# Language adapter repacked as two batches per 128 partitions: weights, bias, ones row, PSUM layout and the tail matmuls

A Trainium2 kernel in raw Bass, reviewed for correctness before it was run.

## The reference

~~~python
import numpy as np
import jax
import jax.numpy as jnp
def _softmax(x, axis=-1):
    return jax.nn.softmax(x, axis=axis)
def _gelu(x):
    return jax.nn.gelu(x, approximate=True)
def _silu(x):
    return jax.nn.silu(x)
def _sigmoid(x):
    return jax.nn.sigmoid(x)
def _layernorm(x, axis=-1, eps=1e-05):
    m = jnp.mean(x, axis=axis, keepdims=True)
    v = jnp.var(x, axis=axis, keepdims=True)
    return (x - m) / jnp.sqrt(v + eps)
def _scatter_add(tgt, idx, src, axis=0):
    return tgt.at[idx].add(src)
def _segment_sum(src, seg, n):
    return jax.ops.segment_sum(src, seg, n)
kernel_name = 'mk_cond_resid_d2_seqx_r8_168db9'
def setup_inputs(seed: int=0):
    np.random.seed(seed)
    _w = jnp.asarray
    def _rec_inputs():
        import jax
        import jax.numpy as jnp
        _rk = jax.random.key(seed)
        x = -0.0005207 + 1.001 * jax.random.normal(jax.random.fold_in(_rk, 1), (16, 128, 128), jnp.float32)
        _lenS = 128 - jax.random.randint(jax.random.fold_in(_rk, 7), (16,), 0, max(1, 128 // 4) + 1, jnp.int32)
        _lenS2 = 128 - jax.random.randint(jax.random.fold_in(_rk, 8), (16,), 0, max(1, 128 // 4) + 1, jnp.int32)
        fside_Bx8_0 = jax.random.uniform(jax.random.fold_in(_rk, 11), (16, 8), jnp.float32, 0.0, 0.556406)
        condB_sharedgateprob = jax.random.uniform(jax.random.fold_in(_rk, 12), (16,), jnp.float32, 0.0, 0.794948)
        itok_B_0_8 = jax.random.randint(jax.random.fold_in(_rk, 13), (16,), 0, 9, jnp.int32)
        return (x, fside_Bx8_0, condB_sharedgateprob, itok_B_0_8)
    x, fside_Bx8_0, condB_sharedgateprob, itok_B_0_8 = _rec_inputs()
    def _L0_cond_setup():
        import jax, jax.numpy as jnp
        import numpy as np
        E, B, S, D, F = (8, 2, 128, 128, 512)
        key = jax.random.key(seed)
        ks = jax.random.split(key, 9)
        sc_d = 1.0 / np.sqrt(D)
        sc_f = 1.0 / np.sqrt(F)
        hidden_states = jax.random.normal(ks[0], (B, S, D), dtype=jnp.float32)
        gating_probs = jax.nn.softmax(jax.random.normal(ks[1], (B, E), dtype=jnp.float32), axis=-1)
        shared_gate_prob = jax.nn.sigmoid(jax.random.normal(ks[2], (B, 1), dtype=jnp.float32))
        Wg = jax.random.normal(ks[3], (E, D, F), dtype=jnp.float32) * sc_d
        Wu = jax.random.normal(ks[4], (E, D, F), dtype=jnp.float32) * sc_d
        Wd = jax.random.normal(ks[5], (E, F, D), dtype=jnp.float32) * sc_f
        Sg = jax.random.normal(ks[6], (D, F), dtype=jnp.float32) * sc_d
        Su = jax.random.normal(ks[7], (D, F), dtype=jnp.float32) * sc_d
        Sd = jax.random.normal(ks[8], (F, D), dtype=jnp.float32) * sc_f
        return {'hidden_states': hidden_states, 'gating_probs': gating_probs, 'shared_gate_prob': shared_gate_prob, 'Wg': Wg, 'Wu': Wu, 'Wd': Wd, 'Sg': Sg, 'Su': Su, 'Sd': Sd}
    _L0_cond_all = _L0_cond_setup()
    _L0_cond_in = {k: v for k, v in _L0_cond_all.items() if k in ('Wg', 'Wu', 'Wd', 'Sg', 'Su', 'Sd')}
    del _L0_cond_all
    def _L1_cond_setup():
        import jax, jax.numpy as jnp
        import numpy as np
        LN_EPS = 1e-05
        key = jax.random.key(seed)
        ks = jax.random.split(key, 8)
        B, S, H, A, L = (32, 256, 128, 32, 10)
        return {'hidden_states': jax.random.normal(ks[0], (B, S, H), dtype=jnp.float32), 'language_ids': jax.random.randint(ks[1], (B,), 0, L, dtype=jnp.int64), 'W1': jax.random.normal(ks[2], (L, H, A), dtype=jnp.float32) * (1.0 / np.sqrt(H)), 'b1': jnp.zeros((L, A), dtype=jnp.float32), 'W2': jax.random.normal(ks[3], (L, A, H), dtype=jnp.float32) * (1.0 / np.sqrt(A)), 'b2': jnp.zeros((L, H), dtype=jnp.float32), 'gamma': jnp.ones((L, H), dtype=jnp.float32), 'beta': jnp.zeros((L, H), dtype=jnp.float32)}
    _L1_cond_all = _L1_cond_setup()
    _L1_cond_in = {k: v for k, v in _L1_cond_all.items() if k in ('W1', 'b1', 'W2', 'b2', 'gamma', 'beta')}
    del _L1_cond_all
    return {'x': x, 'fside_Bx8_0': fside_Bx8_0, 'condB_sharedgateprob': condB_sharedgateprob, 'itok_B_0_8': itok_B_0_8, 'L0_cond_Wg': _L0_cond_in['Wg'], 'L0_cond_Wu': _L0_cond_in['Wu'], 'L0_cond_Wd': _L0_cond_in['Wd'], 'L0_cond_Sg': _L0_cond_in['Sg'], 'L0_cond_Su': _L0_cond_in['Su'], 'L0_cond_Sd': _L0_cond_in['Sd'], 'L1_cond_W1': _L1_cond_in['W1'], 'L1_cond_b1': _L1_cond_in['b1'], 'L1_cond_W2': _L1_cond_in['W2'], 'L1_cond_b2': _L1_cond_in['b2'], 'L1_cond_gamma': _L1_cond_in['gamma'], 'L1_cond_beta': _L1_cond_in['beta']}
def reference(x, fside_Bx8_0, condB_sharedgateprob, itok_B_0_8, L0_cond_Wg, L0_cond_Wu, L0_cond_Wd, L0_cond_Sg, L0_cond_Su, L0_cond_Sd, L1_cond_W1, L1_cond_b1, L1_cond_W2, L1_cond_b2, L1_cond_gamma, L1_cond_beta):
    import jax
    import jax.numpy as jnp
    def _L0_cond_ref(hidden_states, gating_probs, shared_gate_prob, Wg, Wu, Wd, Sg, Su, Sd):
        import jax, jax.numpy as jnp
        import numpy as np
        E, B, S, D, F = (8, 2, 128, 128, 512)
        h = hidden_states
        g = jnp.einsum('bsd,edf->ebsf', h, Wg)
        u = jnp.einsum('bsd,edf->ebsf', h, Wu)
        expert_outs = jnp.einsum('ebsf,efd->ebsd', jax.nn.silu(g) * u, Wd)
        expert_output = jnp.einsum('be,ebsd->bsd', gating_probs, expert_outs)
        shared = jnp.einsum('bsf,fd->bsd', jax.nn.silu(h @ Sg) * (h @ Su), Sd)
        sg = shared_gate_prob[:, :, None]
        return (1.0 - sg) * expert_output + sg * shared
    def _L1_cond_ref(hidden_states, language_ids, W1, b1, W2, b2, gamma, beta):
        import jax, jax.numpy as jnp
        import numpy as np
        LN_EPS = 1e-05
        w1 = W1[language_ids]
        w2 = W2[language_ids]
        h = jnp.einsum('bsh,bha->bsa', hidden_states, w1) + b1[language_ids][:, None, :]
        h = jax.nn.relu(h)
        adapted = jnp.einsum('bsa,bah->bsh', h, w2) + b2[language_ids][:, None, :]
        x = hidden_states + adapted
        mean = jnp.mean(x, axis=-1, keepdims=True)
        var = jnp.mean(jnp.square(x - mean), axis=-1, keepdims=True)
        normed = (x - mean) * jax.lax.rsqrt(var + LN_EPS)
        return normed * gamma[language_ids][:, None, :] + beta[language_ids][:, None, :]
    x = x + _L0_cond_ref(x, fside_Bx8_0, condB_sharedgateprob[:, None], L0_cond_Wg, L0_cond_Wu, L0_cond_Wd, L0_cond_Sg, L0_cond_Su, L0_cond_Sd)
    x = x + _L1_cond_ref(x, itok_B_0_8, L1_cond_W1, L1_cond_b1, L1_cond_W2, L1_cond_b2, L1_cond_gamma, L1_cond_beta)
    return x
_drawn_inputs = setup_inputs
def setup_inputs(seed=0):
    import zlib
    import numpy as np
    out = dict(_drawn_inputs(seed))
    spreads = {'L1_cond_b1': (0.0, 0.296),
     'L1_cond_b2': (0.0, 0.1),
     'L1_cond_gamma': (1.0, 0.2),
     'L1_cond_beta': (0.0, 0.1)}
    factors = {}
    for name, (base, spread) in spreads.items():
        noise = np.random.default_rng([zlib.crc32(name.encode()), seed]).standard_normal(out[name].shape)
        drawn = base * np.exp(spread * noise) if base else spread * noise
        out[name] = jnp.asarray(drawn.astype(out[name].dtype))
    for name, factor in factors.items():
        out[name] = (out[name] * factor).astype(out[name].dtype)
    return out
~~~

## The kernel before

This version passed the check below.

~~~python
from contextlib import ExitStack
import concourse.bass as bass
from concourse import mybir
P = 128
B, S, D = 16, 128, 128
NE, F = 9, 512
CHUNKS = F // P
TILES = 4
BATCHES = B // TILES
N = BATCHES * S
A = 32
LANGS = 10
LAG = 3
LN_EPS = 1e-5
WARM_UP = 9
W_COLS = 3 * F
GX_SLOTS = 3
W_SCALE = 64.0
X_SCALE = 8.0
H_SCALE = 32.0
HIDDEN_RESCALE = H_SCALE / (W_SCALE * X_SCALE)
OUT_RESCALE = 1.0 / (W_SCALE * H_SCALE)
F32 = mybir.dt.float32
F16 = mybir.dt.float16
I32 = mybir.dt.int32
ALU = mybir.AluOpType
ACT = mybir.ActivationFunctionType
GROUPS = [(t, e) for e in range(NE) for t in (0, 1)] + [(2, e) for e in range(NE)] + [(3, e) for e in range(NE)]
STEPS = [(t, e, f) for t, e in GROUPS for f in range(CHUNKS)]
LAST = len(STEPS) - 1
DOWN_STEP = {t: max(n for n, (u, _, _) in enumerate(STEPS) if u == t) + LAG for t in range(TILES)}
JOB_AT = [DOWN_STEP[0] + 1, DOWN_STEP[0] + 21, DOWN_STEP[2] + 1]
GX_AT = {}
for g in range(2, len(GROUPS)):
    for q in range(BATCHES):
        GX_AT.setdefault(max(CHUNKS * (g - 1) - 1 + q, 0), []).append((g, q))
GX_AT[1] = [(1, 0), (1, 1)]
GX_AT[2] = [(1, 2), (1, 3)]
W_AT = {2 * CHUNKS * e + s: (e + 1, third) for e in range(NE - 1) for third, s in enumerate((2, 4, 6))}
def build(nc, xT, weights, gates, language, w1, w2b2, b1, affine, out):
    with ExitStack() as ctx:
        def sb(name, shape, dt):
            return ctx.enter_context(nc.sbuf_tensor(name, shape, dt))
        def bank(name):
            return ctx.enter_context(nc.psum_tensor(name, [P, N], F32))
        def sem(name):
            return ctx.enter_context(nc.semaphore(name))
        x_full = sb("x_full", [P, TILES * N], F32)
        x_hi = sb("x_hi", [P, TILES * N], F16)
        x_lo = sb("x_lo", [P, TILES * N], F16)
        gx_hi = sb("gx_hi", [P, GX_SLOTS * N], F16)
        gx_lo = sb("gx_lo", [P, GX_SLOTS * N], F16)
        w_full = sb("w_full", [P, NE * W_COLS], F32)
        w_hi = sb("w_hi", [P, NE * W_COLS], F16)
        w_lo = sb("w_lo", [P, NE * W_COLS], F16)
        warm = sb("warm", [P, F], F16)
        gates_in = sb("gates_in", [P, B * NE], F32)
        rest = sb("rest", [P, B], F32)
        coef = sb("coef", [P, NE * B], F32)
        silu = sb("silu", [P, 2 * N], F32)
        hidden = sb("hidden", [P, 2 * N], F32)
        h_hi = sb("h_hi", [P, CHUNKS * N], F16)
        h_lo = sb("h_lo", [P, CHUNKS * N], F16)
        ident = sb("ident", [P, P], F32)
        ids = sb("ids", [1, B], I32)
        w1_sb = sb("w1_sb", [P, BATCHES * A], F32)
        w2b2_sb = sb("w2b2_sb", [A + 1, BATCHES * D], F32)
        b1_sb = sb("b1_sb", [A, BATCHES], F32)
        affine_sb = sb("affine_sb", [P, B * 2 * D], F32)
        x2T = sb("x2T", [P, N], F32)
        adapt_h = sb("adapt_h", [A + 1, N], F32)
        x2 = sb("x2", [P, N], F32)
        x2_beta = sb("x2_beta", [P, N], F32)
        y = sb("y", [P, N], F32)
        scaled = sb("scaled", [P, N], F32)
        result = sb("result", [P, TILES * N], F32)
        stats = sb("stats", [P, BATCHES * 6], F32)
        mean_sum = sb("mean_sum", [P, BATCHES], F32)
        mean_diff = sb("mean_diff", [P, BATCHES], F32)
        dev_sum = sb("dev_sum", [P, BATCHES], F32)
        between = sb("between", [P, BATCHES], F32)
        mean = sb("mean", [P, BATCHES], F32)
        var_eps = sb("var_eps", [P, BATCHES], F32)
        rstd = sb("rstd", [P, BATCHES], F32)
        minus_half = sb("minus_half", [P, BATCHES], F32)
        gate_ps = [bank("gate_ps0"), bank("gate_ps1")]
        up_ps = [bank("up_ps0"), bank("up_ps1")]
        moe_ps = [bank("moe_ps0"), bank("moe_ps1")]
        adapt_ps = bank("adapt_ps")
        x2_ps = bank("x2_ps")
        back_ps = adapt_ps
        last_tile = TILES - 1
        last_moe_ps = moe_ps[last_tile % 2]
        tail_in_ps = [adapt_ps, moe_ps[0], x2_ps, last_moe_ps]
        tail_y_ps = gate_ps + up_ps
        gates_loaded = sem("gates_loaded")
        ids_loaded = sem("ids_loaded")
        x_loaded = [sem(f"x_loaded{t}") for t in range(TILES)]
        w0_loaded = [sem(f"w0_loaded{i}") for i in range(3)]
        w_loaded = [sem(f"w_loaded{e}") for e in range(1, NE)]
        adapter_loaded = sem("adapter_loaded")
        affine_loaded = sem("affine_loaded")
        stored = sem("stored")
        warm_ready = sem("warm_ready")
        coef_ready = sem("coef_ready")
        rest_ready = sem("rest_ready")
        x_hi_ready = sem("x_hi_ready")
        x_lo_ready = sem("x_lo_ready")
        x_rest_hi_ready = sem("x_rest_hi_ready")
        x_rest_ready = sem("x_rest_ready")
        w_hi_ready = sem("w_hi_ready")
        w_lo_ready = sem("w_lo_ready")
        gx_hi_ready = sem("gx_hi_ready")
        gx_lo_ready = sem("gx_lo_ready")
        gate_done = sem("gate_done")
        up_done = sem("up_done")
        down_done = sem("down_done")
        silu_ready = sem("silu_ready")
        hidden_ready = sem("hidden_ready")
        h_hi_ready = sem("h_hi_ready")
        h_lo_ready = sem("h_lo_ready")
        ident_zeroed = sem("ident_zeroed")
        consts_ready = sem("consts_ready")
        ones_ready = sem("ones_ready")
        x2T_ready = sem("x2T_ready")
        adapt_done = sem("adapt_done")
        x2_transposed = sem("x2_transposed")
        adapt_h_ready = sem("adapt_h_ready")
        x2_ready = sem("x2_ready")
        back_done = sem("back_done")
        y_ready = sem("y_ready")
        stats_ready = sem("stats_ready")
        halves_ready = sem("halves_ready")
        between_ready = sem("between_ready")
        mean_ready = sem("mean_ready")
        var_eps_ready = sem("var_eps_ready")
        rstd_ready = sem("rstd_ready")
        x2_beta_ready = sem("x2_beta_ready")
        scaled_ready = sem("scaled_ready")
        result_ready = sem("result_ready")
        def cols(tensor, index, width, rows=P):
            return tensor[0:rows, index * width:(index + 1) * width]
        def expert_w(tensor, e, third, f):
            return cols(tensor, (e * 3 + third) * CHUNKS + f, P)
        def gx_part(tensor, g, q):
            return cols(tensor, (g % GX_SLOTS) * BATCHES + q, S)
        gx_order = [(0, q) for q in range(BATCHES)] + [gq for n in sorted(GX_AT) for gq in GX_AT[n]]
        gx_count = {gq: i + 1 for i, gq in enumerate(gx_order)}
        block = ctx.enter_context(nc.Block())
        @block.sync
        def _(sp):
            sp.dma_start(cols(x_full, 0, N), xT[0]).then_inc(x_loaded[0], 16)
            for third in range(2):
                sp.dma_start(cols(w_full, third, F), weights[0, :, third * F:(third + 1) * F]).then_inc(w0_loaded[third], 16)
            sp.dma_start(cols(x_full, 1, N), xT[1]).then_inc(x_loaded[1], 16)
            sp.dma_start(cols(w_full, 2, F), weights[0, :, 2 * F:]).then_inc(w0_loaded[2], 16)
            for e in range(1, NE):
                sp.dma_start(cols(w_full, e, W_COLS), weights[e]).then_inc(w_loaded[e - 1], 16)
                if e in (2, 3):
                    sp.dma_start(cols(x_full, e, N), xT[e]).then_inc(x_loaded[e], 16)
            sp.wait_ge(ids_loaded, 16)
            def load_adapter(t):
                for q in range(BATCHES):
                    lang = sp.value_load(ids[0:1, t * BATCHES + q:t * BATCHES + q + 1], min_val=0, max_val=LANGS - 1)
                    one = bass.ds(lang, 1)
                    sp.dma_start(cols(w1_sb, q, A), w1[one].rearrange("l h a -> (l h) a")).then_inc(adapter_loaded, 16)
                    sp.dma_start(cols(w2b2_sb, q, D, A + 1),
                                 w2b2[one].rearrange("l a h -> (l a) h")).then_inc(adapter_loaded, 16)
                    sp.dma_start(b1_sb[:, q:q + 1], b1[one].rearrange("l a o -> (l a) o")).then_inc(adapter_loaded, 16)
            load_adapter(0)
            for b in range(B):
                lang = sp.value_load(ids[0:1, b:b + 1], min_val=0, max_val=LANGS - 1)
                sp.dma_start(cols(affine_sb, b, 2 * D),
                             affine[bass.ds(lang, 1)].to_broadcast([P, 2 * D])).then_inc(affine_loaded, 16)
            for t in range(TILES - 1):
                sp.wait_ge(back_done, t + 1)
                load_adapter(t + 1)
                sp.wait_ge(result_ready, BATCHES * (t + 1))
                sp.dma_start(out[t].rearrange("s b h -> s (b h)"), cols(result, t, N)).then_inc(stored, 16)
            sp.wait_ge(result_ready, BATCHES * last_tile + BATCHES // 2)
            sp.dma_start(out[last_tile, :, 0:BATCHES // 2].rearrange("s b h -> s (b h)"),
                         cols(result, 2 * last_tile, N // 2)).then_inc(stored, 16)
            sp.wait_ge(stored, 16 * (TILES - 1 + 2))
        @block.tensor
        def _(pe):
            def gate(n):
                t, e, f = STEPS[n]
                hi, lo, psum = expert_w(w_hi, e, 0, f), expert_w(w_lo, e, 0, f), gate_ps[n % 2][:, :]
                if f == 0 and t == 0:
                    pe.wait_ge(w_hi_ready, 3 * e + 1)
                if n > 1:
                    pe.wait_ge(silu_ready, n - 1)
                if n == 0:
                    pe.wait_ge(x_hi_ready, 1)
                nc.tensor.matmul(psum, hi, cols(x_hi, t, N), start=True, stop=False)
                if n == 0:
                    pe.wait_ge(x_lo_ready, 1)
                nc.tensor.matmul(psum, hi, cols(x_lo, t, N), start=False, stop=False)
                if f == 0 and t == 0:
                    pe.wait_ge(w_lo_ready, 3 * e + 1)
                nc.tensor.matmul(psum, lo, cols(x_hi, t, N), start=False, stop=True).then_inc(gate_done, 1)
            def up(n):
                t, e, f = STEPS[n]
                g = n // CHUNKS
                hi, lo, psum = expert_w(w_hi, e, 1, f), expert_w(w_lo, e, 1, f), up_ps[n % 2][:, :]
                if f == 0 and t == 0:
                    pe.wait_ge(w_hi_ready, 3 * e + 2)
                if f == 0:
                    pe.wait_ge(gx_hi_ready, gx_count[g, BATCHES - 1])
                if n > 1:
                    pe.wait_ge(hidden_ready, n - 1)
                nc.tensor.matmul(psum, hi, cols(gx_hi, g % GX_SLOTS, N), start=True, stop=False)
                if f == 0:
                    pe.wait_ge(gx_lo_ready, gx_count[g, BATCHES - 1])
                nc.tensor.matmul(psum, hi, cols(gx_lo, g % GX_SLOTS, N), start=False, stop=False)
                if f == 0 and t == 0:
                    pe.wait_ge(w_lo_ready, 3 * e + 2)
                nc.tensor.matmul(psum, lo, cols(gx_hi, g % GX_SLOTS, N), start=False, stop=True).then_inc(up_done, 1)
            def down(n):
                t, e, f = STEPS[n]
                hi, lo, psum = expert_w(w_hi, e, 2, f), expert_w(w_lo, e, 2, f), moe_ps[t % 2][:, :]
                if f == 0 and t == 0:
                    pe.wait_ge(w_lo_ready, 3 * e + 3)
                if f == 0 and e == 0 and t > 1:
                    pe.wait_ge(x2T_ready, t - 1)
                start, stop = e == 0 and f == 0, e == NE - 1 and f == CHUNKS - 1
                pe.wait_ge(h_hi_ready, n + 1)
                nc.tensor.matmul(psum, hi, cols(h_hi, f, N), start=start, stop=False)
                nc.tensor.matmul(psum, lo, cols(h_hi, f, N), start=False, stop=False)
                pe.wait_ge(h_lo_ready, n + 1)
                nc.tensor.matmul(psum, hi, cols(h_lo, f, N), start=False, stop=stop).then_inc(down_done, 1)
            def adapter_in(t):
                pe.wait_ge(x2T_ready, t + 1)
                pe.wait_ge(adapter_loaded, 16 * 3 * BATCHES * (t + 1))
                if t > 0:
                    pe.wait_ge(y_ready, BATCHES * t)
                    pe.wait_ge(x2_ready, t)
                for q in range(BATCHES):
                    last = nc.tensor.matmul(cols(adapt_ps, q, S, A), cols(w1_sb, q, A), cols(x2T, q, S),
                                            start=True, stop=True)
                last.then_inc(adapt_done, 1)
                pe.wait_ge(consts_ready, 1)
                for q in range(BATCHES):
                    last = nc.tensor.transpose(cols(x2_ps, q, S), cols(x2T, q, S), ident[:, :])
                last.then_inc(x2_transposed, 1)
            def adapter_back(t):
                pe.wait_ge(adapt_h_ready, BATCHES * (t + 1))
                for q in range(BATCHES):
                    last = nc.tensor.matmul(cols(back_ps, q, S), cols(adapt_h, q, S, A + 1),
                                            cols(w2b2_sb, q, D, A + 1), start=True, stop=True)
                last.then_inc(back_done, 1)
            pe.wait_ge(warm_ready, 1)
            for _ in range(WARM_UP):
                nc.tensor.matmul(moe_ps[0][:, :], warm[:, 0:P], warm[:, :], start=True, stop=True)
            gate(0)
            gate(1)
            for n in range(LAST + 1):
                t, e, f = STEPS[n]
                if f == 0 and n < 2 * CHUNKS * NE and t == 1 and e == 0 or f == 0 and n >= 2 * CHUNKS * NE and e == 0:
                    pe.wait_ge(x_rest_ready, t)
                if n > 1:
                    gate(n)
                up(n)
                if n >= LAG:
                    down(n - LAG)
                for job, at in enumerate(JOB_AT):
                    if n == at + 1:
                        adapter_in(job)
                    if n == at + 4:
                        adapter_back(job)
            for n in range(LAST + 1 - LAG, LAST + 1):
                down(n)
            pe.wait_ge(adapter_loaded, 16 * 3 * BATCHES * TILES)
            for q in range(BATCHES):
                pe.wait_ge(x2T_ready, last_tile + q + 1)
                nc.tensor.matmul(tail_in_ps[q][0:A, 0:S], cols(w1_sb, q, A), cols(x2T, q, S),
                                 start=True, stop=True).then_inc(adapt_done, 1)
            for q in range(BATCHES):
                nc.tensor.matmul(tail_y_ps[q][:, 0:D], cols(x2T, q, S), ident[:, :], start=True, stop=False,
                                 is_transpose=True)
                pe.wait_ge(adapt_h_ready, BATCHES * last_tile + q + 1)
                nc.tensor.matmul(tail_y_ps[q][:, 0:D], cols(adapt_h, q, S, A + 1), cols(w2b2_sb, q, D, A + 1),
                                 start=False, stop=True).then_inc(back_done, 1)
            pe.wait_ge(affine_loaded, 16 * B)
            for q in range(BATCHES):
                beta = slice((last_tile * BATCHES + q) * 2 * D + D, (last_tile * BATCHES + q + 1) * 2 * D)
                nc.tensor.matmul(cols(x2_ps, q, S), cols(x2T, q, S), ident[:, :], start=True, stop=False,
                                 is_transpose=True)
                last = nc.tensor.matmul(cols(x2_ps, q, S), adapt_h[A:A + 1, q * S:(q + 1) * S],
                                        affine_sb[A:A + 1, beta], start=False, stop=True)
            last.then_inc(x2_transposed, 1)
        @block.scalar
        def _(act):
            nc.scalar.preload_act_table(ACT.Silu)
            act.dma_start(gates_in[:, :], gates.to_broadcast([P, B * NE])).then_inc(gates_loaded, 16)
            act.dma_start(ids[:, :], language).then_inc(ids_loaded, 16)
            def gated_x_hi(g, q):
                t, e = GROUPS[g]
                batch = t * BATCHES + q
                if t > 0 and e == 0 and q == 0:
                    act.wait_ge(x_loaded[t], 16)
                nc.scalar.activation(gx_part(gx_hi, g, q), cols(x_full, batch, S), ACT.Copy,
                                     scale=coef[:, e * B + batch:e * B + batch + 1]).then_inc(gx_hi_ready, 1)
            def weight_hi(e, third):
                if e == 0:
                    act.wait_ge(w0_loaded[third], 16)
                elif third == 0:
                    act.wait_ge(w_loaded[e - 1], 16)
                nc.scalar.activation(cols(w_hi, 3 * e + third, F), cols(w_full, 3 * e + third, F), ACT.Copy,
                                     scale=W_SCALE).then_inc(w_hi_ready, 1)
            def silu_of(n):
                act.wait_ge(gate_done, n + 1)
                if n > 1:
                    act.wait_ge(hidden_ready, n - 1)
                nc.scalar.activation(cols(silu, n % 2, N), gate_ps[n % 2][:, :], ACT.Silu,
                                     scale=1.0 / W_SCALE).then_inc(silu_ready, 1)
            def hidden_hi(n):
                act.wait_ge(hidden_ready, n + 1)
                nc.scalar.activation(cols(h_hi, n % CHUNKS, N), cols(hidden, n % 2, N), ACT.Copy).then_inc(h_hi_ready, 1)
            def adapter_relu(t):
                act.wait_ge(adapt_done, t + 1)
                act.wait_ge(adapter_loaded, 16 * 3 * BATCHES * (t + 1))
                for q in range(BATCHES):
                    nc.scalar.activation(cols(adapt_h, q, S, A), cols(adapt_ps, q, S, A), ACT.Relu,
                                         bias=b1_sb[:, q:q + 1]).then_inc(adapt_h_ready, 1)
                act.wait_ge(x2_transposed, t + 1)
                if t > 0:
                    act.wait_ge(x2_beta_ready, t)
                    act.wait_ge(y_ready, BATCHES * t)
                nc.scalar.activation(x2[:, :], x2_ps[:, :], ACT.Copy).then_inc(x2_ready, 1)
            act.wait_ge(x_loaded[0], 16)
            nc.scalar.activation(cols(x_hi, 0, N), cols(x_full, 0, N), ACT.Copy).then_inc(x_hi_ready, 1)
            weight_hi(0, 0)
            act.wait_ge(coef_ready, 1)
            for q in range(BATCHES):
                gated_x_hi(0, q)
            weight_hi(0, 1)
            for n in range(LAST + 1):
                silu_of(n)
                if n == 0:
                    weight_hi(0, 2)
                if n > 0:
                    hidden_hi(n - 1)
                if n in W_AT:
                    weight_hi(*W_AT[n])
                for g, q in GX_AT.get(n, ()):
                    gated_x_hi(g, q)
                for job, at in enumerate(JOB_AT):
                    if n == at + 2:
                        adapter_relu(job)
            hidden_hi(LAST)
            for q in range(BATCHES):
                act.wait_ge(adapt_done, last_tile + q + 1)
                nc.scalar.activation(cols(adapt_h, q, S, A), tail_in_ps[q][0:A, 0:S], ACT.Relu,
                                     bias=b1_sb[:, q:q + 1]).then_inc(adapt_h_ready, 1)
            act.wait_ge(result_ready, BATCHES * TILES)
            act.dma_start(out[last_tile, :, BATCHES // 2:].rearrange("s b h -> s (b h)"),
                          cols(result, 2 * TILES - 1, N // 2)).then_inc(stored, 16)
        @block.vector
        def _(dve):
            def gated_x_lo(g, q):
                t, e = GROUPS[g]
                batch = t * BATCHES + q
                dve.wait_ge(gx_hi_ready, gx_count[g, q])
                nc.vector.scalar_tensor_tensor(out=gx_part(gx_lo, g, q), in0=cols(x_full, batch, S),
                                               scalar=coef[:, e * B + batch:e * B + batch + 1],
                                               in1=gx_part(gx_hi, g, q), op0=ALU.mult,
                                               op1=ALU.subtract).then_inc(gx_lo_ready, 1)
            def weight_lo(e, third):
                dve.wait_ge(w_hi_ready, 3 * e + third + 1)
                nc.vector.scalar_tensor_tensor(out=cols(w_lo, 3 * e + third, F), in0=cols(w_full, 3 * e + third, F),
                                               scalar=W_SCALE, in1=cols(w_hi, 3 * e + third, F), op0=ALU.mult,
                                               op1=ALU.subtract).then_inc(w_lo_ready, 1)
            def hidden_of(n):
                dve.wait_ge(silu_ready, n + 1)
                if n > 1:
                    dve.wait_ge(h_lo_ready, n - 1)
                dve.wait_ge(up_done, n + 1)
                nc.vector.scalar_tensor_tensor(out=cols(hidden, n % 2, N), in0=cols(silu, n % 2, N),
                                               scalar=HIDDEN_RESCALE, in1=up_ps[n % 2][:, :], op0=ALU.mult,
                                               op1=ALU.mult).then_inc(hidden_ready, 1)
            def hidden_lo(n):
                dve.wait_ge(h_hi_ready, n + 1)
                nc.vector.tensor_tensor(cols(h_lo, n % CHUNKS, N), cols(hidden, n % 2, N), cols(h_hi, n % CHUNKS, N),
                                        ALU.subtract).then_inc(h_lo_ready, 1)
            def moe_out(t):
                dve.wait_ge(down_done, DOWN_STEP[t] - LAG + 1)
                if t > 0:
                    dve.wait_ge(x2_transposed, t)
                nc.vector.scalar_tensor_tensor(out=x2T[:, :], in0=moe_ps[t % 2][:, :], scalar=OUT_RESCALE,
                                               in1=cols(x_full, t, N), op0=ALU.mult,
                                               op1=ALU.add).then_inc(x2T_ready, 1)
            def norm_stats(t, q):
                done = t * BATCHES + q + 1
                if q == 0:
                    dve.wait_ge(back_done, t + 1)
                    dve.wait_ge(x2_ready, t + 1)
                nc.vector.tensor_tensor(cols(y, q, D), cols(back_ps, q, D), cols(x2, q, D),
                                        ALU.add).then_inc(y_ready, 1)
                dve.wait_ge(y_ready, done)
                nc.vector.bn_stats(cols(stats, q, 6), cols(y, q, D)).then_inc(stats_ready, 1)
            def norm_moments(t):
                half = stats[:, :].rearrange("p (q s) -> p q s", s=6)
                mean_even, dev_even, mean_odd, dev_odd = half[:, :, 1], half[:, :, 2], half[:, :, 4], half[:, :, 5]
                dve.wait_ge(stats_ready, BATCHES * (t + 1))
                nc.vector.tensor_tensor(mean_sum[:, :], mean_even, mean_odd, ALU.add).then_inc(halves_ready, 1)
                nc.vector.tensor_tensor(mean_diff[:, :], mean_even, mean_odd, ALU.subtract).then_inc(halves_ready, 1)
                nc.vector.scalar_tensor_tensor(out=dev_sum[:, :], in0=dev_even, scalar=D * LN_EPS, in1=dev_odd,
                                               op0=ALU.add, op1=ALU.add).then_inc(halves_ready, 1)
                dve.wait_ge(halves_ready, 3 * (t + 1))
                nc.vector.tensor_scalar(mean[:, :], mean_sum[:, :], 0.5, None, ALU.mult).then_inc(mean_ready, 1)
                nc.vector.scalar_tensor_tensor(out=between[:, :], in0=mean_diff[:, :], scalar=0.25,
                                               in1=mean_diff[:, :], op0=ALU.mult,
                                               op1=ALU.mult).then_inc(between_ready, 1)
                dve.wait_ge(between_ready, t + 1)
                nc.vector.scalar_tensor_tensor(out=var_eps[:, :], in0=dev_sum[:, :], scalar=1.0 / D,
                                               in1=between[:, :], op0=ALU.mult,
                                               op1=ALU.add).then_inc(var_eps_ready, 1)
            def norm_scaled(t, q, y_q):
                gamma = cols(affine_sb, 2 * (t * BATCHES + q), D)
                nc.vector.scalar_tensor_tensor(out=cols(scaled, q, D), in0=y_q, scalar=mean[:, q:q + 1], in1=gamma,
                                               op0=ALU.subtract, op1=ALU.mult).then_inc(scaled_ready, 1)
            def norm_result(t, q, x2_beta_q):
                dve.wait_ge(rstd_ready, t + 1)
                dve.wait_ge(scaled_ready, t * BATCHES + q + 1)
                nc.vector.scalar_tensor_tensor(out=cols(result, t * BATCHES + q, D), in0=cols(scaled, q, D),
                                               scalar=rstd[:, q:q + 1], in1=x2_beta_q,
                                               op0=ALU.mult, op1=ALU.add).then_inc(result_ready, 1)
            def norm_out(t, q):
                dve.wait_ge(affine_loaded, 16 * B)
                dve.wait_ge(mean_ready, t + 1)
                norm_scaled(t, q, cols(y, q, D))
                dve.wait_ge(x2_beta_ready, t + 1)
                norm_result(t, q, cols(x2_beta, q, D))
            def job_part(t, at):
                if 5 <= at < 9:
                    norm_stats(t, at - 5)
                if at == 9:
                    norm_moments(t)
                if 11 <= at < 15:
                    norm_out(t, at - 11)
            nc.vector.memset(warm[:, :], 0.0).then_inc(warm_ready, 1)
            nc.vector.memset(adapt_h[A:A + 1, :], 1.0).then_inc(ones_ready, 1)
            dve.wait_ge(x_hi_ready, 1)
            nc.vector.tensor_tensor(cols(x_lo, 0, N), cols(x_full, 0, N), cols(x_hi, 0, N),
                                    ALU.subtract).then_inc(x_lo_ready, 1)
            weight_lo(0, 0)
            dve.wait_ge(coef_ready, 1)
            for q in range(BATCHES):
                gated_x_lo(0, q)
            weight_lo(0, 1)
            for n in range(LAST + 1):
                hidden_of(n)
                for job, at in enumerate(JOB_AT):
                    if n == at:
                        moe_out(job)
                if n == 0:
                    weight_lo(0, 2)
                if n > 0:
                    hidden_lo(n - 1)
                if n in W_AT:
                    weight_lo(*W_AT[n])
                for g, q in GX_AT.get(n, ()):
                    gated_x_lo(g, q)
                for job, at in enumerate(JOB_AT):
                    job_part(job, n - at)
            hidden_lo(LAST)
            dve.wait_ge(down_done, LAST + 1)
            for q in range(BATCHES):
                nc.vector.scalar_tensor_tensor(out=cols(x2T, q, S), in0=cols(last_moe_ps, q, S), scalar=OUT_RESCALE,
                                               in1=cols(x_full, last_tile * BATCHES + q, S), op0=ALU.mult,
                                               op1=ALU.add).then_inc(x2T_ready, 1)
            for q in range(BATCHES):
                dve.wait_ge(back_done, last_tile + q + 1)
                nc.vector.bn_stats(cols(stats, q, 6), tail_y_ps[q][:, 0:D]).then_inc(stats_ready, 1)
            norm_moments(last_tile)
            dve.wait_ge(mean_ready, TILES)
            for q in range(BATCHES):
                norm_scaled(last_tile, q, tail_y_ps[q][:, 0:D])
            dve.wait_ge(x2_transposed, TILES)
            for q in range(BATCHES):
                norm_result(last_tile, q, cols(x2_ps, q, D))
        @block.gpsimd
        def _(pool):
            pool.wait_ge(gates_loaded, 16)
            shared_in = gates_in[:, B * (NE - 1):]
            nc.gpsimd.tensor_scalar(rest[:, :], shared_in, -X_SCALE, X_SCALE, ALU.mult,
                                    ALU.add).then_inc(rest_ready, 1)
            nc.gpsimd.tensor_scalar(coef[:, (NE - 1) * B:], shared_in, X_SCALE, None, ALU.mult)
            pool.wait_ge(rest_ready, 1)
            per_expert = coef[:, 0:(NE - 1) * B].rearrange("p (e b) -> p e b", b=B)
            nc.gpsimd.tensor_tensor(per_expert, gates_in[:, 0:B * (NE - 1)].rearrange("p (b e) -> p e b", b=B),
                                    rest[:, :].rearrange("p (o b) -> p o b", o=1).to_broadcast([P, NE - 1, B]),
                                    ALU.mult).then_inc(coef_ready, 1)
            for t in range(1, TILES):
                pool.wait_ge(x_loaded[t], 16)
                nc.gpsimd.tensor_copy(cols(x_hi, t, N), cols(x_full, t, N)).then_inc(x_rest_hi_ready, 1)
                pool.wait_ge(x_rest_hi_ready, t)
                nc.gpsimd.tensor_tensor(cols(x_lo, t, N), cols(x_full, t, N), cols(x_hi, t, N),
                                        ALU.subtract).then_inc(x_rest_ready, 1)
            nc.gpsimd.memset(ident[:, :], 0.0).then_inc(ident_zeroed, 1)
            nc.gpsimd.memset(minus_half[:, :], -0.5).then_inc(ident_zeroed, 1)
            pool.wait_ge(ident_zeroed, 2)
            nc.gpsimd.affine_select(out=ident[:, :], in_=ident[:, :], compare_op=ALU.not_equal, fill=1.0, base=0,
                                    pattern=[[-1, P]], channel_multiplier=1).then_inc(consts_ready, 1)
            affine_v = affine_sb[:, :].rearrange("p (q two h) -> p q two h", two=2, h=D)
            x2_v = x2[:, :].rearrange("p (q h) -> p q h", h=D)
            x2_beta_v = x2_beta[:, :].rearrange("p (q h) -> p q h", h=D)
            pool.wait_ge(affine_loaded, 16 * B)
            for t in range(TILES):
                if t < last_tile:
                    pool.wait_ge(x2_ready, t + 1)
                    if t > 0:
                        pool.wait_ge(result_ready, BATCHES * t)
                    beta = affine_v[:, t * BATCHES:(t + 1) * BATCHES, 1]
                    nc.gpsimd.tensor_tensor(x2_beta_v, x2_v, beta, ALU.add).then_inc(x2_beta_ready, 1)
                pool.wait_ge(var_eps_ready, t + 1)
                nc.gpsimd.tensor_tensor(rstd[:, :], var_eps[:, :], minus_half[:, :], ALU.pow).then_inc(rstd_ready, 1)
_OUT = "out_dram"
def kernel(**inputs):
    import numpy as np
    import concourse.bacc as bacc
    from concourse.bass_utils import run_bass_kernel_spmd
    a = {name: np.asarray(value) for name, value in inputs.items()}
    wg = np.concatenate([a["L0_cond_Wg"], a["L0_cond_Sg"][None]])
    wu = np.concatenate([a["L0_cond_Wu"], a["L0_cond_Su"][None]])
    wd = np.concatenate([a["L0_cond_Wd"], a["L0_cond_Sd"][None]])
    wd = wd.reshape(NE, CHUNKS, P, D).transpose(0, 2, 1, 3).reshape(NE, P, F)
    arrays = {
        "xT": a["x"].reshape(TILES, N, D).transpose(0, 2, 1),
        "weights": np.concatenate([wg, wu, wd], axis=2),
        "gates": np.concatenate([a["fside_Bx8_0"].reshape(1, -1), a["condB_sharedgateprob"].reshape(1, B)], axis=1),
        "language": a["itok_B_0_8"].reshape(1, B),
        "w1": a["L1_cond_W1"],
        "w2b2": np.concatenate([a["L1_cond_W2"], a["L1_cond_b2"][:, None]], axis=1),
        "b1": a["L1_cond_b1"][:, :, None],
        "affine": np.concatenate([a["L1_cond_gamma"], a["L1_cond_beta"]], axis=1),
    }
    nc = bacc.Bacc("TRN2", target_bir_lowering=False, num_devices=1)
    args = []
    for name in list(arrays):
        arrays[name] = np.ascontiguousarray(arrays[name])
        args.append(nc.dram_tensor(name, arrays[name].shape, mybir.dt.from_np(arrays[name].dtype),
                                   kind="ExternalInput").ap())
    out = nc.dram_tensor(_OUT, (TILES, S, BATCHES, D), F32, kind="ExternalOutput").ap()
    build(nc, *args, out)
    done = run_bass_kernel_spmd(nc, [arrays], core_ids=[0])
    return done.results[0][_OUT].transpose(0, 2, 1, 3).reshape(B, S, D)
~~~

## The change

The adapter stage stacks two batches on the partition axis, at partitions 0 and 64, so that one Relu covers a pair and a job needs two activations instead of four. Each 32-column `w1` is padded with zeros to 64 columns, and the bias column carries a 1.0 just below the real biases, so the Relu itself produces the ones row that multiplies `b2` and, in the tail, beta. The back projections of the two halves use different row groups of the array, so they go to separate PSUM banks, `adapt_ps` and `x2_ps`. Pool presets the padding once, before the first adapter load.

~~~diff
--- before.py
+++ after.py
@@ -8,8 +8,10 @@
 TILES = 4
 BATCHES = B // TILES
 N = BATCHES * S
 A = 32
+TALL = 64
+PAIRS = BATCHES // 2
 LANGS = 10
 LAG = 3
 LN_EPS = 1e-5
 WARM_UP = 9
@@ -62,14 +64,14 @@
         h_hi = sb("h_hi", [P, CHUNKS * N], F16)
         h_lo = sb("h_lo", [P, CHUNKS * N], F16)
         ident = sb("ident", [P, P], F32)
         ids = sb("ids", [1, B], I32)
-        w1_sb = sb("w1_sb", [P, BATCHES * A], F32)
-        w2b2_sb = sb("w2b2_sb", [A + 1, BATCHES * D], F32)
-        b1_sb = sb("b1_sb", [A, BATCHES], F32)
+        w1_sb = sb("w1_sb", [P, BATCHES * TALL], F32)
+        w2b2_sb = sb("w2b2_sb", [P, PAIRS * D], F32)
+        b1_sb = sb("b1_sb", [P, PAIRS], F32)
         affine_sb = sb("affine_sb", [P, B * 2 * D], F32)
         x2T = sb("x2T", [P, N], F32)
-        adapt_h = sb("adapt_h", [A + 1, N], F32)
+        adapt_h = sb("adapt_h", [P, PAIRS * S], F32)
         x2 = sb("x2", [P, N], F32)
         x2_beta = sb("x2_beta", [P, N], F32)
         y = sb("y", [P, N], F32)
         scaled = sb("scaled", [P, N], F32)
@@ -87,9 +89,9 @@
         up_ps = [bank("up_ps0"), bank("up_ps1")]
         moe_ps = [bank("moe_ps0"), bank("moe_ps1")]
         adapt_ps = bank("adapt_ps")
         x2_ps = bank("x2_ps")
-        back_ps = adapt_ps
+        back_ps = [adapt_ps, x2_ps]
         last_tile = TILES - 1
         last_moe_ps = moe_ps[last_tile % 2]
         tail_in_ps = [adapt_ps, moe_ps[0], x2_ps, last_moe_ps]
         tail_y_ps = gate_ps + up_ps
@@ -120,9 +122,10 @@
         h_hi_ready = sem("h_hi_ready")
         h_lo_ready = sem("h_lo_ready")
         ident_zeroed = sem("ident_zeroed")
         consts_ready = sem("consts_ready")
-        ones_ready = sem("ones_ready")
+        adapter_zeroed = sem("adapter_zeroed")
+        adapter_preset = sem("adapter_preset")
         x2T_ready = sem("x2T_ready")
         adapt_done = sem("adapt_done")
         x2_transposed = sem("x2_transposed")
         adapt_h_ready = sem("adapt_h_ready")
@@ -141,8 +144,11 @@
         def cols(tensor, index, width, rows=P):
             return tensor[0:rows, index * width:(index + 1) * width]
         def expert_w(tensor, e, third, f):
             return cols(tensor, (e * 3 + third) * CHUNKS + f, P)
+        def stacked(tensor, q, width, rows=TALL):
+            low = q % 2 * TALL
+            return tensor[low:low + rows, q // 2 * width:(q // 2 + 1) * width]
         def gx_part(tensor, g, q):
             return cols(tensor, (g % GX_SLOTS) * BATCHES + q, S)
         gx_order = [(0, q) for q in range(BATCHES)] + [gq for n in sorted(GX_AT) for gq in GX_AT[n]]
         gx_count = {gq: i + 1 for i, gq in enumerate(gx_order)}
@@ -158,16 +164,17 @@
                 sp.dma_start(cols(w_full, e, W_COLS), weights[e]).then_inc(w_loaded[e - 1], 16)
                 if e in (2, 3):
                     sp.dma_start(cols(x_full, e, N), xT[e]).then_inc(x_loaded[e], 16)
             sp.wait_ge(ids_loaded, 16)
+            sp.wait_ge(adapter_preset, 2)
             def load_adapter(t):
                 for q in range(BATCHES):
                     lang = sp.value_load(ids[0:1, t * BATCHES + q:t * BATCHES + q + 1], min_val=0, max_val=LANGS - 1)
                     one = bass.ds(lang, 1)
-                    sp.dma_start(cols(w1_sb, q, A), w1[one].rearrange("l h a -> (l h) a")).then_inc(adapter_loaded, 16)
-                    sp.dma_start(cols(w2b2_sb, q, D, A + 1),
+                    sp.dma_start(w1_sb[:, q * TALL:q * TALL + A], w1[one].rearrange("l h a -> (l h) a")).then_inc(adapter_loaded, 16)
+                    sp.dma_start(stacked(w2b2_sb, q, D, A + 1),
                                  w2b2[one].rearrange("l a h -> (l a) h")).then_inc(adapter_loaded, 16)
-                    sp.dma_start(b1_sb[:, q:q + 1], b1[one].rearrange("l a o -> (l a) o")).then_inc(adapter_loaded, 16)
+                    sp.dma_start(stacked(b1_sb, q, 1, A), b1[one].rearrange("l a o -> (l a) o")).then_inc(adapter_loaded, 16)
             load_adapter(0)
             for b in range(B):
                 lang = sp.value_load(ids[0:1, b:b + 1], min_val=0, max_val=LANGS - 1)
                 sp.dma_start(cols(affine_sb, b, 2 * D),
@@ -235,20 +242,21 @@
                 if t > 0:
                     pe.wait_ge(y_ready, BATCHES * t)
                     pe.wait_ge(x2_ready, t)
                 for q in range(BATCHES):
-                    last = nc.tensor.matmul(cols(adapt_ps, q, S, A), cols(w1_sb, q, A), cols(x2T, q, S),
+                    last = nc.tensor.matmul(stacked(adapt_ps, q, S), cols(w1_sb, q, TALL), cols(x2T, q, S),
                                             start=True, stop=True)
                 last.then_inc(adapt_done, 1)
                 pe.wait_ge(consts_ready, 1)
                 for q in range(BATCHES):
                     last = nc.tensor.transpose(cols(x2_ps, q, S), cols(x2T, q, S), ident[:, :])
                 last.then_inc(x2_transposed, 1)
             def adapter_back(t):
-                pe.wait_ge(adapt_h_ready, BATCHES * (t + 1))
+                pe.wait_ge(adapt_h_ready, PAIRS * (t + 1))
+                pe.wait_ge(x2_ready, t + 1)
                 for q in range(BATCHES):
-                    last = nc.tensor.matmul(cols(back_ps, q, S), cols(adapt_h, q, S, A + 1),
-                                            cols(w2b2_sb, q, D, A + 1), start=True, stop=True)
+                    last = nc.tensor.matmul(cols(back_ps[q % 2], q // 2, D), stacked(adapt_h, q, S, A + 1),
+                                            stacked(w2b2_sb, q, D, A + 1), start=True, stop=True)
                 last.then_inc(back_done, 1)
             pe.wait_ge(warm_ready, 1)
             for _ in range(WARM_UP):
                 nc.tensor.matmul(moe_ps[0][:, :], warm[:, 0:P], warm[:, :], start=True, stop=True)
@@ -272,23 +280,24 @@
                 down(n)
             pe.wait_ge(adapter_loaded, 16 * 3 * BATCHES * TILES)
             for q in range(BATCHES):
                 pe.wait_ge(x2T_ready, last_tile + q + 1)
-                nc.tensor.matmul(tail_in_ps[q][0:A, 0:S], cols(w1_sb, q, A), cols(x2T, q, S),
+                nc.tensor.matmul(stacked(tail_in_ps[q][:, 0:S], q % 2, S), cols(w1_sb, q, TALL), cols(x2T, q, S),
                                  start=True, stop=True).then_inc(adapt_done, 1)
             for q in range(BATCHES):
                 nc.tensor.matmul(tail_y_ps[q][:, 0:D], cols(x2T, q, S), ident[:, :], start=True, stop=False,
                                  is_transpose=True)
-                pe.wait_ge(adapt_h_ready, BATCHES * last_tile + q + 1)
-                nc.tensor.matmul(tail_y_ps[q][:, 0:D], cols(adapt_h, q, S, A + 1), cols(w2b2_sb, q, D, A + 1),
+                pe.wait_ge(adapt_h_ready, PAIRS * last_tile + q + 1)
+                nc.tensor.matmul(tail_y_ps[q][:, 0:D], stacked(adapt_h, q, S, A + 1), stacked(w2b2_sb, q, D, A + 1),
                                  start=False, stop=True).then_inc(back_done, 1)
             pe.wait_ge(affine_loaded, 16 * B)
             for q in range(BATCHES):
                 beta = slice((last_tile * BATCHES + q) * 2 * D + D, (last_tile * BATCHES + q + 1) * 2 * D)
                 nc.tensor.matmul(cols(x2_ps, q, S), cols(x2T, q, S), ident[:, :], start=True, stop=False,
                                  is_transpose=True)
-                last = nc.tensor.matmul(cols(x2_ps, q, S), adapt_h[A:A + 1, q * S:(q + 1) * S],
-                                        affine_sb[A:A + 1, beta], start=False, stop=True)
+                ones = q % 2 * TALL + A
+                last = nc.tensor.matmul(cols(x2_ps, q, S), adapt_h[ones:ones + 1, q // 2 * S:(q // 2 + 1) * S],
+                                        affine_sb[ones:ones + 1, beta], start=False, stop=True)
             last.then_inc(x2_transposed, 1)
         @block.scalar
         def _(act):
             nc.scalar.preload_act_table(ACT.Silu)
@@ -319,11 +328,11 @@
                 nc.scalar.activation(cols(h_hi, n % CHUNKS, N), cols(hidden, n % 2, N), ACT.Copy).then_inc(h_hi_ready, 1)
             def adapter_relu(t):
                 act.wait_ge(adapt_done, t + 1)
                 act.wait_ge(adapter_loaded, 16 * 3 * BATCHES * (t + 1))
-                for q in range(BATCHES):
-                    nc.scalar.activation(cols(adapt_h, q, S, A), cols(adapt_ps, q, S, A), ACT.Relu,
-                                         bias=b1_sb[:, q:q + 1]).then_inc(adapt_h_ready, 1)
+                for pair in range(PAIRS):
+                    nc.scalar.activation(cols(adapt_h, pair, S), cols(adapt_ps, pair, S), ACT.Relu,
+                                         bias=b1_sb[:, pair:pair + 1]).then_inc(adapt_h_ready, 1)
                 act.wait_ge(x2_transposed, t + 1)
                 if t > 0:
                     act.wait_ge(x2_beta_ready, t)
                     act.wait_ge(y_ready, BATCHES * t)
@@ -350,10 +359,10 @@
                         adapter_relu(job)
             hidden_hi(LAST)
             for q in range(BATCHES):
                 act.wait_ge(adapt_done, last_tile + q + 1)
-                nc.scalar.activation(cols(adapt_h, q, S, A), tail_in_ps[q][0:A, 0:S], ACT.Relu,
-                                     bias=b1_sb[:, q:q + 1]).then_inc(adapt_h_ready, 1)
+                nc.scalar.activation(stacked(adapt_h, q, S), stacked(tail_in_ps[q][:, 0:S], q % 2, S), ACT.Relu,
+                                     bias=stacked(b1_sb, q, 1)).then_inc(adapt_h_ready, 1)
             act.wait_ge(result_ready, BATCHES * TILES)
             act.dma_start(out[last_tile, :, BATCHES // 2:].rearrange("s b h -> s (b h)"),
                           cols(result, 2 * TILES - 1, N // 2)).then_inc(stored, 16)
         @block.vector
@@ -394,9 +403,9 @@
                 done = t * BATCHES + q + 1
                 if q == 0:
                     dve.wait_ge(back_done, t + 1)
                     dve.wait_ge(x2_ready, t + 1)
-                nc.vector.tensor_tensor(cols(y, q, D), cols(back_ps, q, D), cols(x2, q, D),
+                nc.vector.tensor_tensor(cols(y, q, D), cols(back_ps[q % 2], q // 2, D), cols(x2, q, D),
                                         ALU.add).then_inc(y_ready, 1)
                 dve.wait_ge(y_ready, done)
                 nc.vector.bn_stats(cols(stats, q, 6), cols(y, q, D)).then_inc(stats_ready, 1)
             def norm_moments(t):
@@ -439,9 +448,8 @@
                     norm_moments(t)
                 if 11 <= at < 15:
                     norm_out(t, at - 11)
             nc.vector.memset(warm[:, :], 0.0).then_inc(warm_ready, 1)
-            nc.vector.memset(adapt_h[A:A + 1, :], 1.0).then_inc(ones_ready, 1)
             dve.wait_ge(x_hi_ready, 1)
             nc.vector.tensor_tensor(cols(x_lo, 0, N), cols(x_full, 0, N), cols(x_hi, 0, N),
                                     ALU.subtract).then_inc(x_lo_ready, 1)
             weight_lo(0, 0)
@@ -497,8 +505,14 @@
                 nc.gpsimd.tensor_copy(cols(x_hi, t, N), cols(x_full, t, N)).then_inc(x_rest_hi_ready, 1)
                 pool.wait_ge(x_rest_hi_ready, t)
                 nc.gpsimd.tensor_tensor(cols(x_lo, t, N), cols(x_full, t, N), cols(x_hi, t, N),
                                         ALU.subtract).then_inc(x_rest_ready, 1)
+            nc.gpsimd.memset(b1_sb[:, :], 0.0).then_inc(adapter_zeroed, 1)
+            nc.gpsimd.memset(w1_sb[:, :], 0.0).then_inc(adapter_preset, 1)
+            pool.wait_ge(adapter_zeroed, 1)
+            for low in (0, TALL):
+                last = nc.gpsimd.memset(b1_sb[low + A:low + A + 1, :], 1.0)
+            last.then_inc(adapter_preset, 1)
             nc.gpsimd.memset(ident[:, :], 0.0).then_inc(ident_zeroed, 1)
             nc.gpsimd.memset(minus_half[:, :], -0.5).then_inc(ident_zeroed, 1)
             pool.wait_ge(ident_zeroed, 2)
             nc.gpsimd.affine_select(out=ident[:, :], in_=ident[:, :], compare_op=ALU.not_equal, fill=1.0, base=0,
~~~

## The check

The check is the build for the chip, then a run in the instruction-level simulator with its race detector on. The run must end, and the outputs must be finite and agree with the reference within bounds. The ways it can end:

A. it passes
B. a data race: two accesses to the same memory (SBUF, PSUM or DRAM) that nothing orders, a PSUM bank conflict among them
C. a semaphore race: a wait that different increments can meet, or an increment or clear that is not ordered with a wait and can change what the wait sees
D. deadlock or hang: instructions wait on each other for ever, whether the build finds the cycle, the simulator stops, or the run times out
E. NaN or inf turns up in an output or on the way
F. wrong values: finite, but they differ from the reference by more than the check allows
G. a read of memory that was never written or still holds another tile's data, or an access out of bounds
H. the build refuses the kernel: no space, an operand or instruction that the hardware rules do not allow, or a check of the builder such as low-precision accumulation
I. the chip stops the program with an error

## The review, before the run

**Padding and ones row.** Pool zeroes `b1_sb` and `w1_sb`, waits `adapter_zeroed`, then sets rows 32 and 96 of `b1_sb` to 1.0. SP waits `adapter_preset` 2, and exactly two increments exist. The DMAs write only columns `q*64..q*64+31` of `w1_sb` and rows 0..31 and 64..95 of `b1_sb`, so the padding survives all four loads. PE and ACT see the presets through `adapter_loaded`. The first ones memset has no increment of its own, but the later Pool memset carries one. `coef` already relied on that pattern.

**Uninitialised reads.** Each input matmul writes 64 partitions, and the two halves fill all 128 before the paired Relu. Padding rows give relu(0+0)=0, and rows 32 and 96 give relu(0+1)=1. `w2b2_sb` is read only in the 33 rows per half that are loaded. Safe.

**x2_ps reused as `back_ps[1]`.** The ACT copy to `x2` must finish first, and `adapter_back` now has `pe.wait_ge(x2_ready, t + 1)`. DVE reads both banks after `back_done`. The next `adapter_in` waits `y_ready` 4t, which covers all four reads. In the tail, q=2 writes `x2_ps` after `x2T_ready` 6. DVE reaches that only after job 2's `norm_stats` at steps 116..119 of 143. Safe.

**Row and column tiles.** The back matmuls at rows 0 and 64 alternate between two banks, so different row tiles do not meet in one bank. The input matmuls of a job share a bank, but with K=128 they all use one row tile. Safe.

**Counts.** `adapt_h_ready` rises by 2 per job, so it stands at 6 after three jobs. The tail waits 6+q+1 and ACT increments once per q. `adapter_loaded` still gets 12 DMAs of 16 per load. Safe.

**Deadlock.** PE waits `x2_ready` at step `at+4`. ACT issues that copy at `at+2`, after `silu_of(at+2)` and `hidden_hi(at+1)`, which supply what PE needs to arrive there. `x2_beta_ready` and `y_ready` of the previous job come from steps well before. SP's new wait depends on Pool, which needs from other engines only `gates_loaded`, whose DMA ACT issues before any wait, and `x_loaded[1..3]`, already issued. No cycle.

**Reload hazards.** `load_adapter(t+1)` follows `back_done`, which follows the Relu's bias read and both uses of the weights. `adapt_h` is rewritten only after a later PE `adapt_done`. Safe.

**Space.** The resized tensors shrink in total. SBUF stays near 190 KiB per partition, and PSUM stays at eight banks.

**Numerics.** The arithmetic is the same sums plus exact zeros, so no new rounding matters.

**Operand legality.** Input matmuls have K=128, M=64 and output at partition 0 or 64. Back matmuls have K=33 at partition 0 or 64, which fits a 64-row tile. Tail activations start at 0 or 64 with 64 partitions. These look legal.

The remaining case is the tail beta matmul. With `ones = q % 2 * TALL + A`, q=1 and q=3 give 64+32=96. Both `adapt_h[ones:ones + 1, ...]` and `affine_sb[ones:ones + 1, beta]` then start at partition 96 with K=1. The old code used only partition 32 here, and no other matmul operand in either version starts at 96.

No explicit tile position is passed, so the builder must derive row 96 from the operand. The Trainium skill, page "TensorE: Matmul & The Clock Gate", lists 96 among the array's row positions. That argues the silicon can do it. The same page calls quadrant 3 of the weight bus selection buggy and unsupported, and a builder may accept only 0, 32 and 64 when it infers the position. Nothing in the code closes this. The values themselves would be right, because row 96 holds 1.0 and `affine_sb` is broadcast to all partitions.

**Least trust:** the partition-96 stationary and moving operands of the tail beta matmul.

A 0.39, B 0.04, C 0.01, D 0.01, E 0.01, F 0.02, G 0.02, H 0.49, I 0.01.

Forecast: H.

## The result

The version failed with a data race.

~~~text
RaceCondition: Serialization hazard (Pool instruction with Q7 core 2 writing SBUF partitions 32-47 then Pool instruction with Q7 core 0 writing SBUF partitions 32-47): the earlier instruction is Pool instruction #16 and engine Pool is only synchronized with Pool instructions through #15 when the current instruction issues; two Q7 cores both reading, or both writing, the same 16 SBUF partitions at the same time can corrupt data and hang the Pool engine (seen on trn2 hardware). Make the Pool engine wait for the earlier instruction's completion before it issues the current one.
Earlier instruction:
I-5152 :  PL Memset out=[dt.float32@w1_sb_set:[[256, 128], [1, 256]]] mode=Const constant=0  update:S[adapter_preset]++1
Current instruction:
I-5154 :  PL Memset wait:S[adapter_zeroed]>=1 out=[dt.float32@b1_sb_set+64:[[2, 1], [1, 2]]] mode=Const constant=1065353216 
~~~

## The repair

A later version passed the same check. Against the failing version:

~~~diff
--- before.py
+++ after.py
@@ -123,7 +123,6 @@
         h_lo_ready = sem("h_lo_ready")
         ident_zeroed = sem("ident_zeroed")
         consts_ready = sem("consts_ready")
-        adapter_zeroed = sem("adapter_zeroed")
         adapter_preset = sem("adapter_preset")
         x2T_ready = sem("x2T_ready")
         adapt_done = sem("adapt_done")
@@ -294,9 +293,8 @@
                 beta = slice((last_tile * BATCHES + q) * 2 * D + D, (last_tile * BATCHES + q + 1) * 2 * D)
                 nc.tensor.matmul(cols(x2_ps, q, S), cols(x2T, q, S), ident[:, :], start=True, stop=False,
                                  is_transpose=True)
-                ones = q % 2 * TALL + A
-                last = nc.tensor.matmul(cols(x2_ps, q, S), adapt_h[ones:ones + 1, q // 2 * S:(q // 2 + 1) * S],
-                                        affine_sb[ones:ones + 1, beta], start=False, stop=True)
+                last = nc.tensor.matmul(cols(x2_ps, q, S), adapt_h[A:A + 1, q // 2 * S:(q // 2 + 1) * S],
+                                        affine_sb[A:A + 1, beta], start=False, stop=True)
             last.then_inc(x2_transposed, 1)
         @block.scalar
         def _(act):
@@ -506,12 +504,8 @@
                 pool.wait_ge(x_rest_hi_ready, t)
                 nc.gpsimd.tensor_tensor(cols(x_lo, t, N), cols(x_full, t, N), cols(x_hi, t, N),
                                         ALU.subtract).then_inc(x_rest_ready, 1)
-            nc.gpsimd.memset(b1_sb[:, :], 0.0).then_inc(adapter_zeroed, 1)
             nc.gpsimd.memset(w1_sb[:, :], 0.0).then_inc(adapter_preset, 1)
-            pool.wait_ge(adapter_zeroed, 1)
-            for low in (0, TALL):
-                last = nc.gpsimd.memset(b1_sb[low + A:low + A + 1, :], 1.0)
-            last.then_inc(adapter_preset, 1)
+            nc.gpsimd.memset(b1_sb[:, :], 1.0).then_inc(adapter_preset, 1)
             nc.gpsimd.memset(ident[:, :], 0.0).then_inc(ident_zeroed, 1)
             nc.gpsimd.memset(minus_half[:, :], -0.5).then_inc(ident_zeroed, 1)
             pool.wait_ge(ident_zeroed, 2)
~~~

## Which parts matter

Each of these was run through the same check:

- only the part of the repair at lines 297 to 299 (from `ones = q % 2 * TALL + A`) of the failing version: failed with a data race, as before
- only the part of the repair at lines 509 to 514 (from `nc.gpsimd.memset(b1_sb[:, :], 0.0).then_inc(adapter_zeroed, 1)`) of the failing version: failed with a data race ("PsumBankConflict: PSUM bank conflict (core 0): PE WRITE(x2_ps) and the earlier PE WRITE(x2_ps) both use PSUM bank 7, partitions 0-31, and nothing orders them: the earlier instruction is PE instruction #1355 and engine PE is only synchronized with PE instructions through #1345. PSUM collision: two Tensor Engine matmuls from different row tiles (stationary operands at SBUF partitions 32 and 96, tiling mode 32x128) write the same PSUM bank quadrant (partitions 0-127 and 0-127) without ordering. The PE array runs different row tiles of one tiling mode concur")
- the repair without its part at lines 126 to 126 (from `adapter_zeroed = sem("adapter_zeroed")`) of the failing version: passed the check
- the repair without its part at lines 297 to 299 (from `ones = q % 2 * TALL + A`) of the failing version: failed with a data race ("PsumBankConflict: PSUM bank conflict (core 0): PE WRITE(x2_ps) and the earlier PE WRITE(x2_ps) both use PSUM bank 7, partitions 0-31, and nothing orders them: the earlier instruction is PE instruction #1355 and engine PE is only synchronized with PE instructions through #1345. PSUM collision: two Tensor Engine matmuls from different row tiles (stationary operands at SBUF partitions 32 and 96, tiling mode 32x128) write the same PSUM bank quadrant (partitions 0-127 and 0-127) without ordering. The PE array runs different row tiles of one tiling mode concur")

## Why

**The fault the run stopped on.** Pool issues these lines in this order:

- `nc.gpsimd.memset(b1_sb[:, :], 0.0).then_inc(adapter_zeroed, 1)`
- `nc.gpsimd.memset(w1_sb[:, :], 0.0).then_inc(adapter_preset, 1)`
- `pool.wait_ge(adapter_zeroed, 1)`
- `last = nc.gpsimd.memset(b1_sb[low + A:low + A + 1, :], 1.0)`

The wait covers the zeroing of `b1_sb`, which is the data dependence. It says nothing about the `w1_sb` memset issued after that zeroing. This is why the message has Pool synchronized only through #15 while the `w1_sb` memset is #16.

The current instruction writes `b1_sb_set+64`. A row of `b1_sb` has `PAIRS` = 2 elements, so the offset is partition 64 / 2 = 32, the `low` = 0 trip. The value 1065353216 is the bit pattern of 1.0.

The tool gives that one-partition memset to Q7 core 0. In the 128-partition `w1_sb` memset, partitions 32-47 belong to core 2. Two cores may then write one group of 16 partitions at once. The two tensors share no byte, but the rule concerns the partition group and not the data.

By the same rule, the memset at partition 96 and the following full memset of `ident` also look exposed. Nothing waits on the ones memsets before `ident`. No message printed here reaches them.

**A second fault behind it.** The tail uses `ones = q % 2 * TALL + A`, so the beta matmuls alternate between row 32 (q = 0, 2) and row 96 (q = 1, 3). All of them write all 128 partitions of one bank, `x2_ps`. With the Pool part repaired alone, the run stops on that: row tiles at partitions 32 and 96, tiling mode 32x128, same bank, unordered. The transposes between the beta matmuls did not count as ordering.

**The repair.** Lines 509 to 514 now fill all of `b1_sb` with 1.0 in one memset. Every Pool memset there spans 128 partitions, so each core stays on its own group and no wait is needed between these memsets. The bias DMAs overwrite rows 0..31 and 64..95. Rows 32 and 96 stay 1.0. The other padding rows now yield ones in `adapt_h` instead of zeros, but the back matmuls read only `A + 1` = 33 rows per half. `adapter_preset` still gets the two increments that SP waits for.

Lines 297 to 299 read the ones row and beta at partition 32 for every q. All the beta matmuls then share one row tile, as before the change. The row holds 1.0 in both column blocks, and PE has already waited for all four tail Relus.

Both are cures, since each removes the overlap itself. The runs show that both are needed. The tail part alone fails with a data race as before, and the Pool part alone fails on the PSUM conflict. Removing `adapter_zeroed` is tidying, because the repair without that line passed.

**Not settled.** Waits may be another cure for the Pool fault: `adapter_preset` 1 before the ones memsets and 2 before the `ident` memset (not run). The printed text does not say which two beta matmuls collided. The first pair in code order is q = 0 and q = 1.

## On a chip

Harm is possible, not certain: the tool message says that such Pool overlap can corrupt data and hang the engine and was seen on trn2 hardware, but no chip run of this kernel is shown. For the second fault, the Trainium skill's page "PSUM — Partial Sum Buffer" reports error 1004 when different row tiles of one tiling mode write one bank and quadrant at four or more columns. Whether the full-array transposes between these matmuls would keep them apart on silicon is not shown.

## The review in hindsight

The review forecast H and gave B 0.04. It passed the Pool sequence with "The first ones memset has no increment of its own, but the later Pool memset carries one." That checks only when other engines may read the presets. It did not ask whether Pool's own instructions overlap.

The code showed the gap. `adapter_zeroed` is raised by the memset issued before that of `w1_sb`, so nothing orders that memset against the ones memsets, and these alone start at partitions 32 and 96 and cover one partition. The Trainium skill's page "GPSIMD Engine Reference" warns that consecutive Pool instructions are no barrier between the Q7 cores. It does not say that a memset starting at partition 32 goes to core 0; it says that core k serves partitions 16k to 16k+15, which read literally keeps partition 32 with core 2 in both memsets. Only the tool message shows otherwise, so the page alone could not establish this race.

The place of least trust did hold a real fault, but for another reason than the one given. The builder accepted partition 96, as the partial runs show. What went wrong there was the row tile. The review wrote "so different row tiles do not meet in one bank" about the back matmuls, and did not apply the same test to the tail, where rows 32 and 96 both write `x2_ps`.

## What to carry to other kernels

When a Pool instruction covers only some partitions or starts off partition 0, check it against every Pool instruction still in flight near it, even on unrelated tensors; a wait on the data dependence may leave a later instruction uncovered. Filling all 128 partitions and letting DMA, once it has waited for the fill, overwrite the real rows can remove the need for a partial write. When operands are repacked onto other start partitions, list the row tile and the PSUM bank of every matmul that uses them, the tail's included. After one race is repaired, expect that the check may have been hiding a second.
